# Three GraphSAGE layers with layer normalisation, mean edge aggregation and residual

A Trainium2 kernel in raw Bass, and a series of changes to it. Each change is traced through the code, then its result is given.

For each of three layers the kernel normalises node rows tile by tile, multiplies them by `Wr` as sums of high and low parts, then gathers source rows per edge tile, projects them, scans sums over edges with equal destination and adds the results into the node table. During layer 0 it also prepares the graph: it counts destinations with one-hot matmuls, sorts each edge tile by destination, and looks up each edge's destination count. SP issues the plain DMAs, Pool the masks, some splits and the indirect DMAs, PE the matmuls and transposes, and ACT and DVE the elementwise work. PSUM is eight tensors `bank[0]` to `bank[7]`, with `bank[2]` and `bank[3]` used for graph preparation, lookups and projections in turn. Each engine runs its own instruction stream, and explicit semaphores with counted waits order the engines, the ring slots and the banks.

## The inputs

The reference program's inputs, by name, type and shape:

~~~text
x: float32 [10000, 512]
src: int32 [5000]
dst: int32 [5000]
L0_gnn_Wp0: float32 [512, 512]
L0_gnn_bp0: float32 [512]
L0_gnn_Wl0: float32 [512, 512]
L0_gnn_bl0: float32 [512]
L0_gnn_Wr0: float32 [512, 512]
L0_gnn_g0: float32 [512]
L0_gnn_be0: float32 [512]
L0_gnn_Wp1: float32 [512, 512]
L0_gnn_bp1: float32 [512]
L0_gnn_Wl1: float32 [512, 512]
L0_gnn_bl1: float32 [512]
L0_gnn_Wr1: float32 [512, 512]
L0_gnn_g1: float32 [512]
L0_gnn_be1: float32 [512]
L0_gnn_Wp2: float32 [512, 512]
L0_gnn_bp2: float32 [512]
L0_gnn_Wl2: float32 [512, 512]
L0_gnn_bl2: float32 [512]
L0_gnn_Wr2: float32 [512, 512]
~~~

## The kernel

This version passes the check below. Parts that the changes do not touch are left out, as marked.

~~~python
from contextlib import ExitStack
import concourse.bass as bass
from concourse import mybir
P = 128
ALU = mybir.AluOpType
ACT = mybir.ActivationFunctionType
F32 = mybir.dt.float32
F32R = mybir.dt.float32r
BF16 = mybir.dt.bfloat16
I32 = mybir.dt.int32
EPS = 1e-5
LAYERS = 3
DMA = 16
CONSTS = 8
IN_RING = 8
XN_RING = 4
XT_RING = 3
OUT_RING = 4
RES_RING = 4
HOT_RING = 4
SORT_RING = 4
PLACE_RING = 3
STEP_RING = 4
ROW_CHUNKS = 4
GROUP = 4
AHEAD_RELU = 9
AHEAD_STATS = 8
AHEAD_MEAN = 7
AHEAD_STD = 6
AHEAD_XN = 5
AHEAD_TURN = 2
EDGE_TURNS_AT = 2
STEP_SPLIT_P = 8
STEP_SHIFT_P = 14
STEP_LOAD_L = 16
STEP_SPLIT_L = 30
STEP_LOAD_R = 2
STEP_SHIFT_COLS = 8
STEP_SPLIT_R = 12
STEP_ROWS_FLOAT = -5
STEP_LOAD_ROWS = -1
STEP_RANK = 2
STEP_SORT = 4
STEP_SORTED = 45
STEP_LOOKUP = 48
LOOKUPS = 2
STEP_SHARE = 71
def sage_kernel(nc, x_in, src_cols, dst_cols, dst_rows, weights, out):
    N, D = x_in.shape
    EDGE_TILES, EDGE_ROWS = dst_rows.shape
    K = D // P
    NODE_TILES = -(-N // P)
    LAST_ROWS = N - (NODE_TILES - 1) * P
    GROUPS = EDGE_TILES // GROUP
    GROUP_ROWS = GROUP * EDGE_ROWS
    PAD_NODE = NODE_TILES * P
    TABLE_ROWS = PAD_NODE + P
# ... lines 58 to 60 left out
    with ExitStack() as ctx:
        def sb(name, shape, dt):
            return ctx.enter_context(nc.sbuf_tensor(name, shape, dt))
        def sem(name):
            return ctx.enter_context(nc.semaphore(name))
        def sems(name, n):
            return [sem(f"{name}{i}") for i in range(n)]
        node_x = nc.dram_tensor("node_x", [PAD_NODE, D], F32).ap()
        node_z = nc.dram_tensor("node_z", [TABLE_ROWS, D], F32).ap()
        dst_table = nc.dram_tensor("dst_table", [EDGE_TILES, EDGE_ROWS], F32).ap()
        bank = [ctx.enter_context(nc.psum_tensor(f"bank{i}", [P, 512], F32)) for i in range(8)]
# ... lines 72 to 147 left out
        ones_done = sem("ones_done")
        pads_done = sem("pads_done")
        next_done = sem("next_done")
        spare_cleared = sem("spare_cleared")
        graph_loaded = sem("graph_loaded")
        rows_loaded = sem("rows_loaded")
        rows_float = sem("rows_float")
        rows_stored = sem("rows_stored")
        digits = sem("digits")
        hot_done = sem("hot_done")
# ... lines 158 to 162 left out
        reached_done = sem("reached_done")
        looked_up = sem("looked_up")
        count_read = sem("count_read")
        share_done = sem("share_done")
        row_loaded = sems("row_loaded", ROW_CHUNKS)
        keys_done = sem("keys_done")
        values_done = sem("values_done")
        placed = sem("placed")
        perm_done = sem("perm_done")
        number_b_done = sem("number_b_done")
        tile_sorted = sem("tile_sorted")
        row_sorted = sem("row_sorted")
        carry_done = sem("carry_done")
        order_steps = sem("order_steps")
        number_done = sem("number_done")
# ... lines 178 to 221 left out
        def turns(t, ring):
            return t // ring + 1
        def uses(count, ring, slot):
            return -(-(count - slot) // ring)
        def node_dma(l, t, ring):
            return DMA * (l * uses(NODE_TILES, ring, t % ring) + turns(t, ring))
        def edge_dma(l, t, ring):
            return DMA * (l * uses(EDGE_TILES, ring, t % ring) + turns(t, ring))
        def all_xn_stored(eng, l):
            for s in range(XN_RING):
                eng.wait_ge(n_xn_stored[s], DMA * (l + 1) * uses(NODE_TILES, XN_RING, s))
        def all_z_stored(eng, l):
            for s in range(OUT_RING):
                eng.wait_ge(n_stored[s], DMA * (l + 1) * uses(NODE_TILES, OUT_RING, s))
        def is_node(t):
            return 0 <= t < NODE_TILES
        def node_xt(buf, t):
            s = t % XT_RING
            return buf[1][:, s * K * P:(s + 1) * K * P]
        def edge_xt(buf, t):
            g, i = t // GROUP, t % GROUP
            return buf[g % 2][:].rearrange("p (k c) -> p k c", k=K)[:, :, i * EDGE_ROWS:(i + 1) * EDGE_ROWS]
        def edge_bank(t):
            return (t + NODE_TILES) % 2
        NODE_STEPS = range(-AHEAD_RELU, NODE_TILES + 1)
        block = ctx.enter_context(nc.Block())
        @block.sync
        def _(sp):
            def load_b(m, l):
                sp.dma_start(stage[:], weights[l]["W" + m].rearrange("(k p) n -> p k n", p=P)
                             ).then_inc(b_loaded, DMA)
            def load_r(l):
                for k in range(K):
                    sp.dma_start(stage[:, k, :], weights[l]["Wr"][k * P:(k + 1) * P, :]
                                 ).then_inc(r_loaded[k], DMA)
            def load_node(l, t):
                slot = t % IN_RING
                rows = LAST_ROWS if l == 0 and t == NODE_TILES - 1 else P
                if t >= IN_RING:
                    sp.wait_ge(n_xn, l * NODE_TILES + t - IN_RING + 1)
                source = x_in if l == 0 else node_z
                sp.dma_start(rows_in[0:rows, slot, :], source[t * P:t * P + rows, :]).then_inc(n_loaded[slot], DMA)
            def load_rows(c):
                tiles = EDGE_TILES // ROW_CHUNKS
                sp.wait_ge(rows_stored, DMA)
                sp.dma_start(dst_row[:, c * tiles:(c + 1) * tiles, :].rearrange("p t e -> p (t e)"),
                             dst_table[c * tiles:(c + 1) * tiles, :].rearrange("(a t) e -> a (t e)", a=1)
                             .to_broadcast([P, tiles * EDGE_ROWS])).then_inc(row_loaded[c], DMA)
            load_node(0, 0)
            load_r(0)
            for t in range(1, 4):
                load_node(0, t)
            sp.wait_ge(pads_done, 2)
            sp.dma_start(dst_i[0:EDGE_ROWS, :], dst_cols).then_inc(graph_loaded, DMA)
            sp.dma_start(src_i[0:EDGE_ROWS, :], src_cols).then_inc(graph_loaded, DMA)
            sp.dma_start(rows_i, dst_rows).then_inc(rows_loaded, DMA)
            sp.dma_start(bias_z[:], weights[0]["bl"].rearrange("(a n) -> a n", a=1).to_broadcast([P, D])
                         ).then_inc(bias_z_loaded, DMA)
            sp.dma_start(bias_p_stage[:], weights[0]["bp"]).then_inc(bias_p_loaded, DMA)
            for t in range(4, IN_RING):
                load_node(0, t)
            sp.wait_ge(spare_cleared, 1)
            sp.dma_start(node_z[PAD_NODE:TABLE_ROWS, :], rows_out[:, 0, :]).then_inc(n_stored[0], DMA)
            sp.dma_start(out[PAD_NODE:TABLE_ROWS, :], rows_out[:, 0, :]).then_inc(n_stored[0], DMA)
            for l in range(LAYERS):
                target = node_z if l + 1 < LAYERS else out
                if l:
                    sp.wait_ge(e_added, DMA * EDGE_TILES * l)
                    for t in range(IN_RING):
                        load_node(l, t)
                    sp.wait_ge(low_done["r"], K * (l + 1))
                    sp.wait_ge(shift_z_product, l)
                    load_b("p", l)
                for i in NODE_STEPS:
# ... lines 296 to 301 left out
                    t = i + 3
                    if l == LAYERS - 1 and is_node(t):
                        slot = t % RES_RING
                        rows = LAST_ROWS if t == NODE_TILES - 1 else P
                        if t >= RES_RING:
                            sp.wait_ge(n_out, l * NODE_TILES + t - RES_RING + 1)
                        sp.dma_start(residual[0:rows, slot, :], x_in[t * P:t * P + rows, :]
                                     ).then_inc(res_loaded[slot], DMA)
                    t = i + AHEAD_XN
                    if is_node(t):
                        slot = t % XN_RING
                        sp.wait_ge(n_xn, l * NODE_TILES + t + 1)
                        sp.dma_start(node_x[t * P:(t + 1) * P, :], xn[:, slot, :]).then_inc(n_xn_stored[slot], DMA)
                    t = i + AHEAD_XN + IN_RING
                    if t >= IN_RING and is_node(t):
                        load_node(l, t)
                    if l == 0 and i == STEP_ROWS_FLOAT:
                        sp.wait_ge(rows_float, 1)
                        sp.dma_start(dst_table, row_keys).then_inc(rows_stored, DMA)
                    if l == 0 and 0 <= i - STEP_LOAD_ROWS < ROW_CHUNKS:
                        load_rows(i - STEP_LOAD_ROWS)
                    if l == 0 and i == 1:
                        sp.wait_ge(low_done["r"], K)
                        load_b("p", 0)
                    if i == STEP_LOAD_L:
                        sp.wait_ge(low_done["p"], K * (l + 1))
                        if l:
                            sp.wait_ge(shift_p_product, l)
                        load_b("l", l)
                if l + 1 < LAYERS:
                    sp.wait_ge(low_done["l"], K * (l + 1))
                    sp.wait_ge(e_product, l * EDGE_TILES + STEP_LOAD_R)
                    load_r(l + 1)
                    for buf, name in ((gain, "g"), (shift, "be")):
                        sp.dma_start(buf[:], weights[l + 1][name]).then_inc(affine_loaded, DMA)
                    if l:
                        sp.wait_ge(bias_z_done, l)
# ... lines 339 to 348 left out
        def _(pool):
            G = nc.gpsimd
            def triangle(buf, compare, sign=1):
                G.affine_select(out=buf[:], in_=ones[:], compare_op=compare, fill=0.0, base=0,
                                pattern=[[sign, P]], channel_multiplier=-sign).then_inc(consts, 1)
            G.memset(eps[:], EPS).then_inc(consts, 1)
            G.memset(ones[:], 1.0).then_inc(ones_done, 1)
            pool.wait_ge(ones_done, 1)
            triangle(ident, ALU.is_equal)
            G.memset(dst_i[:], PAD_NODE).then_inc(pads_done, 1)
            G.memset(src_i[:], 0).then_inc(pads_done, 1)
            G.memset(continues[:], 1.0).then_inc(pads_done, 1)
            G.memset(in_order[:], 0.0).then_inc(pads_done, 1)
            G.memset(carry[:], 0.0).then_inc(pads_done, 1)
            G.iota(column_no[:], pattern=[[1, P]], base=0, channel_multiplier=0,
                   allow_small_or_imprecise_dtypes=True).then_inc(consts, 1)
            G.iota(spare_row[:], pattern=[[1, 1]], base=PAD_NODE, channel_multiplier=1,
# ... lines 366 to 368 left out
            G.iota(first_node[:], pattern=[[1, 1]], base=1, channel_multiplier=P,
                   allow_small_or_imprecise_dtypes=True).then_inc(consts, 1)
            G.affine_select(out=step_down[:], in_=ones[:], compare_op=ALU.is_equal, fill=0.0, base=-1,
                            pattern=[[1, P]], channel_multiplier=-1).then_inc(next_done, 1)
            G.affine_select(out=after[:], in_=ones[:], compare_op=ALU.is_equal, fill=0.0, base=1,
                            pattern=[[1, P]], channel_multiplier=-1).then_inc(consts, 1)
            G.memset(rows_out[:, 0, :], 0.0).then_inc(spare_cleared, 1)
            G.memset(rows_out[:, 1:OUT_RING, :], 0.0).then_inc(consts, 1)
            def split_l(l, k):
                pool.wait_ge(high_done["l"], K * l + k + 1)
                G.tensor_tensor(w_low["l"][:, k, :], stage[:, k, :], w_high["l"][:, k, :].bitcast(F32),
                                ALU.subtract).then_inc(low_done["l"], 1)
            def gather(l, t):
                slot = t % IN_RING
                if t >= IN_RING:
                    pool.wait_ge(e_turned, l * EDGE_TILES + t - IN_RING + 1)
                G.indirect_dma_start(
                    out=rows_in[:, slot, :], out_offset=None, in_=node_x,
                    in_offset=bass.IndirectOffsetOnAxis(ap=sorted_src[:, t:t + 1], axis=0)
                ).then_inc(e_gathered[slot], DMA)
            def add_rows(l, t):
                e = l * EDGE_TILES + t
                slot = t % OUT_RING
                pool.wait_ge(e_out, e + 1)
                if e:
                    pool.wait_ge(e_added, DMA * e)
                G.indirect_dma_start(
                    out=node_z if l + 1 < LAYERS else out,
                    out_offset=bass.IndirectOffsetOnAxis(ap=into_i[:, t:t + 1], axis=0),
                    in_=rows_out[:, slot, :], in_offset=None, compute_op=ALU.add
                ).then_inc(e_added, DMA)
            pool.wait_ge(consts, CONSTS)
            def count_masks(t):
                if t == 0:
                    pool.wait_ge(digits, 5)
                if t >= HOT_RING:
                    pool.wait_ge(counted, t - HOT_RING + 1)
                for a, digit in enumerate((hi_f, lo_f)):
                    last = G.tensor_scalar(hot[:, t % HOT_RING, a, :], column_no[:], digit[:, t:t + 1], None,
                                           ALU.is_equal)
                last.then_inc(hot_done, 1)
            def order_mask(t):
                pool.wait_ge(placed, t + 1)
                if t >= SORT_RING:
                    pool.wait_ge(tile_sorted, t - SORT_RING + 1)
                G.tensor_scalar(perm[0:EDGE_ROWS, t % SORT_RING, :], column_no[0:EDGE_ROWS, 0:EDGE_ROWS],
                                place[0:EDGE_ROWS, t:t + 1], None, ALU.is_equal).then_inc(perm_done, 1)
            def reach_mask(t):
                if t >= STEP_RING:
                    pool.wait_ge(looked_up, t - STEP_RING + 1)
                G.tensor_scalar(reached[:, t % STEP_RING, :], dst_row[:, t, :], first_node[:], None, ALU.is_ge
                                ).then_inc(reached_done, 1)
            for t in range(EDGE_TILES + 2):
                if t < EDGE_TILES:
                    count_masks(t)
                if 0 <= t - 2 < EDGE_TILES:
                    order_mask(t - 2)
            for k in range(K):
                split_l(0, k)
            pool.wait_ge(row_sorted, EDGE_TILES)
            for t in range(EDGE_TILES):
                reach_mask(t)
            for l in range(LAYERS):
                if 0 < l < LAYERS - 1:
                    for k in range(K):
                        split_l(l, k)
                if l == LAYERS - 1:
                    pool.wait_ge(bias_z_done, l)
                    for t in range(NODE_TILES):
                        slot = t % RES_RING
                        pool.wait_ge(res_loaded[slot], DMA * turns(t, RES_RING))
                        G.tensor_tensor(residual[:, slot, :], residual[:, slot, :], bias_z[:], ALU.add
                                        ).then_inc(res_done, 1)
                        if 0 <= t - STEP_SPLIT_L - 2 < K:
                            split_l(l, t - STEP_SPLIT_L - 2)
                if l == 0:
                    pool.wait_ge(src_ready, 1)
                all_xn_stored(pool, l)
                for t in range(2 * IN_RING):
                    gather(l, t)
                if l == 0:
                    pool.wait_ge(into_ready, 1)
                    pool.wait_ge(n_stored[0], 2 * DMA)
                for s in range(EDGE_TILES):
                    if s + 2 * IN_RING < EDGE_TILES:
                        gather(l, s + 2 * IN_RING)
                    if s == 1:
                        pool.wait_ge(n_stored[0], DMA * ((l + 1) * uses(NODE_TILES, OUT_RING, 0) + 2))
                        for q in range(1, OUT_RING):
                            pool.wait_ge(n_stored[q], DMA * (l + 1) * uses(NODE_TILES, OUT_RING, q))
                    if s >= 1:
                        add_rows(l, s - 1)
                add_rows(l, EDGE_TILES - 1)
        @block.tensor
        def _(pe):
            pe.wait_ge(consts, CONSTS)
            def node_turn(l, t):
                n = l * NODE_TILES + t
                pe.wait_ge(n_xn, n + 1)
                if n >= 2:
                    pe.wait_ge(n_xt_low, n - 1)
                for k in range(K):
                    last = nc.tensor.transpose(bank[t % 2][:, k * P:(k + 1) * P],
                                               xn[:, t % XN_RING, k * P:(k + 1) * P], ident[:])
                last.then_inc(n_turned, 1)
            def node_product(l, t):
# ... lines 475 to 479 left out
                for k in range(K):
                    if t == 0:
                        pe.wait_ge(low_done["r"], K * l + k + 1)
                    psum = bank[4 + t % 4][:]
                    nc.tensor.matmul(psum, low[:, k, :], w_high["r"][:, k, :], start=(k == 0), stop=False)
                    nc.tensor.matmul(psum, high[:, k, :], w_low["r"][:, k, :], start=False, stop=False)
                    last = nc.tensor.matmul(psum, high[:, k, :], w_high["r"][:, k, :],
                                            start=False, stop=(k == K - 1))
                last.then_inc(n_product, 1)
            def count(t):
                pe.wait_ge(hot_done, t + 1)
                nc.tensor.matmul(bank[2][:, 0:P], hot[:, t % HOT_RING, 0, :], hot[:, t % HOT_RING, 1, :],
                                 start=(t == 0), stop=(t == EDGE_TILES - 1)).then_inc(counted, 1)
            def sort(t):
# ... lines 494 to 497 left out
                if t >= 1:
                    pe.wait_ge(row_sorted, t)
                order = perm[0:EDGE_ROWS, t % SORT_RING, :]
                nc.tensor.matmul(bank[3][0:EDGE_ROWS, P + 4 * t:P + 4 * t + 4], order, values[0:EDGE_ROWS, t, :],
                                 start=True, stop=True)
                for a in range(2):
                    last = nc.tensor.matmul(bank[3][:, 0:EDGE_ROWS], number_b[0:EDGE_ROWS, t % PLACE_RING, a, :],
                                            order, start=(a == 0), stop=(a == 1))
                last.then_inc(tile_sorted, 1)
            def next_and_steps():
                pe.wait_ge(number_done, 1)
                pe.wait_ge(counts_copied, 1)
                nc.tensor.matmul(bank[2][0:EDGE_ROWS, P:P + EDGE_TILES], after[0:EDGE_ROWS, 0:EDGE_ROWS],
                                 sorted_number[0:EDGE_ROWS, :], start=True, stop=True).then_inc(next_product, 1)
                pe.wait_ge(steps_made, 1)
                pe.wait_ge(row_sorted, EDGE_TILES)
                nc.tensor.matmul(bank[3][:, 0:P], step_down[:], counts, start=True, stop=True
                                 ).then_inc(steps_product, 1)
            def lookup(t):
                pe.wait_ge(reached_done, t + 1)
                if t == 0:
                    pe.wait_ge(steps_copied, 1)
                    pe.wait_ge(into_ready, 1)
                if t >= 2:
                    pe.wait_ge(count_read, t - 1)
                for a in range(2):
                    last = nc.tensor.matmul(bank[2 + t % 2][0:EDGE_ROWS, 0:P], reached[:, t % STEP_RING, :],
                                            steps_b[:, a, :], start=(a == 0), stop=(a == 1))
                last.then_inc(looked_up, 1)
            def shift_p(l):
                pe.wait_ge(b_loaded, DMA * (2 * l + 1))
                pe.wait_ge(affine_loaded, 2 * DMA * l)
                for m in range(K):
                    for k in range(K):
                        last = nc.tensor.matmul(bank[2][:, m:m + 1], stage[:, k, m * P:(m + 1) * P],
                                                shift[:, k:k + 1], start=(k == 0), stop=(k == K - 1))
                last.then_inc(shift_p_product, 1)
            def shift_z(l):
                pe.wait_ge(shift_cols_done, l)
                pe.wait_ge(e_h_pre, EDGE_TILES * l)
                for k in range(K):
                    pe.wait_ge(r_loaded[k], DMA * (l + 1))
                    last = nc.tensor.matmul(bank[3][:], shift_cols[:, k, :], stage[:, k, :],
                                            start=(k == 0), stop=(k == K - 1))
                last.then_inc(shift_z_product, 1)
            def edge_turn(l, t):
# ... lines 544 to 549 left out
                for k in range(K):
                    last = nc.tensor.transpose(bank[edge_bank(t)][:, k * P:(k + 1) * P],
                                               rows_in[:, t % IN_RING, k * P:(k + 1) * P], ident[:])
                last.then_inc(e_turned, 1)
            def project(l, g, m):
# ... lines 555 to 563 left out
                for k in range(K):
                    nc.tensor.matmul(psum, w_high["p"][:, k, cols], low[:, k, :], start=(k == 0), stop=False)
                    nc.tensor.matmul(psum, w_high["p"][:, k, cols], high[:, k, :], start=False, stop=False)
                    last = nc.tensor.matmul(psum, w_low["p"][:, k, cols], high[:, k, :],
                                            start=False, stop=(k == K - 1))
                last.then_inc(e_projected, 1)
            def edge_product(l, t):
# ... lines 571 to 580 left out
                for m in range(K):
                    high, low = h_high[:, g % 2, m, rows], h_low[:, g % 2, m, rows]
                    nc.tensor.matmul(psum, low, w_high["l"][:, m, :], start=(m == 0), stop=False)
                    nc.tensor.matmul(psum, high, w_low["l"][:, m, :], start=False, stop=False)
                    last = nc.tensor.matmul(psum, high, w_high["l"][:, m, :], start=False, stop=(m == K - 1))
                last.then_inc(e_product, 1)
            for l in range(LAYERS):
                for i in NODE_STEPS:
# ... lines 589 to 596 left out
                    if l == 0 and i == STEP_SORTED + 1:
                        next_and_steps()
                    if l == 0 and STEP_LOOKUP <= i < STEP_LOOKUP + EDGE_TILES // LOOKUPS:
                        for q in range(LOOKUPS):
                            lookup((i - STEP_LOOKUP) * LOOKUPS + q)
                    if l and i == STEP_SHIFT_P:
                        shift_p(l)
# ... lines 604 to 620 left out
        def _(act):
            S = nc.scalar
            act.wait_ge(consts, CONSTS)
            def high_r(l, k):
                act.wait_ge(r_loaded[k], DMA * (l + 1))
                if l:
                    act.wait_ge(affine_loaded, 2 * DMA * l)
                    act.wait_ge(n_product, NODE_TILES * l)
                S.activation(w_high["r"][:, k, :], stage[:, k, :], ACT.Identity,
                             scale=gain[:, k:k + 1] if l else 1.0).then_inc(high_done["r"], 1)
            def high_p(l, k):
                act.wait_ge(b_loaded, DMA * (2 * l + 1))
                S.activation(w_high["p"][:, k, :], stage[:, k, :], ACT.Identity,
                             scale=gain[:, k:k + 1] if l else 1.0).then_inc(high_done["p"], 1)
            def high_l(l, k):
                act.wait_ge(b_loaded, DMA * (2 * l + 2))
                S.activation(w_high["l"][:, k, :], stage[:, k, :], ACT.Identity).then_inc(high_done["l"], 1)
            def node_xt_high(l, t):
                n = l * NODE_TILES + t
                act.wait_ge(n_turned, n + 1)
                if n >= XT_RING:
                    act.wait_ge(n_product, n - XT_RING + 1)
                S.activation(node_xt(xt_high, t), bank[t % 2][:], ACT.Identity if l else ACT.Relu
                             ).then_inc(n_xt_high, 1)
            def node_relu(l, t):
                slot = t % IN_RING
                act.wait_ge(n_loaded[slot], node_dma(l, t, IN_RING))
                S.activation(rows_in[:, slot, :], rows_in[:, slot, :], ACT.Relu).then_inc(n_relu, 1)
            def node_std(l, t):
                slot = t % IN_RING
                act.wait_ge(n_mean, l * NODE_TILES + t + 1)
                S.activation(std[:, slot:slot + 1], mean[:, slot, 1:2], ACT.Sqrt, bias=eps[:]).then_inc(n_std, 1)
            def node_norm(l, t):
                n = l * NODE_TILES + t
                slot, to = t % IN_RING, t % XN_RING
                act.wait_ge(n_off, n + 1)
                if t >= XN_RING:
                    act.wait_ge(n_xn_stored[to], node_dma(l, t - XN_RING, XN_RING))
                    act.wait_ge(n_turned, n - XN_RING + 1)
                S.activation(xn[:, to, :], rows_in[:, slot, :], ACT.Identity, bias=off[:, slot:slot + 1],
                             scale=rstd[:, slot:slot + 1]).then_inc(n_xn, 1)
            def edge_xt_high(l, t):
                e, g = l * EDGE_TILES + t, t // GROUP
                act.wait_ge(e_turned, e + 1)
                if t == GROUP:
                    act.wait_ge(n_product, NODE_TILES * (l + 1))
                if g >= 2 and t % GROUP == 0:
                    act.wait_ge(e_projected, l * EDGE_TILES + (g - 1) * GROUP)
                S.activation(edge_xt(xt_high, t),
                             bank[edge_bank(t)][:].rearrange("p (k m) -> p k m", k=K)[:, :, 0:EDGE_ROWS],
                             ACT.Identity if l else ACT.Relu).then_inc(e_xt_high, 1)
            def h_high_of(l, g, m):
                act.wait_ge(e_h_sum, l * EDGE_TILES + g * GROUP + m + 1)
                if g >= 2 and m == 0:
                    act.wait_ge(e_product, l * EDGE_TILES + (g - 1) * GROUP)
                S.activation(h_high[:, g % 2, m, :], h_pre[:, m % 2, :], ACT.Identity).then_inc(e_h_high, 1)
            def number_b_of(t):
                if t == 0:
                    act.wait_ge(values_done, 4)
                if t >= PLACE_RING:
                    act.wait_ge(tile_sorted, t - PLACE_RING + 1)
                for a in range(2):
                    last = S.activation(number_b[0:EDGE_ROWS, t % PLACE_RING, a, :], ones[0:EDGE_ROWS, :],
                                        ACT.Identity, scale=number[0:EDGE_ROWS, a, t:t + 1])
                last.then_inc(number_b_done, 1)
            def sorted_row(t):
                act.wait_ge(tile_sorted, t + 1)
                S.activation(dst_row[:, t, :], bank[3][:, 0:EDGE_ROWS], ACT.Identity).then_inc(row_sorted, 1)
            def edge_out(l, t):
                e, slot = l * EDGE_TILES + t, t % OUT_RING
# ... lines 691 to 739 left out
        def _(dve):
            V = nc.vector
            dve.wait_ge(consts, CONSTS)
            def low_of(m, l, k):
                dve.wait_ge(high_done[m], K * l + k + 1)
                V.scalar_tensor_tensor(out=w_low[m][:, k, :], in0=stage[:, k, :],
                                       scalar=gain[:, k:k + 1] if l else 1.0,
                                       in1=w_high[m][:, k, :].bitcast(F32), op0=ALU.mult, op1=ALU.subtract
                                       ).then_inc(low_done[m], 1)
            def node_xt_low(l, t):
                dve.wait_ge(n_xt_high, l * NODE_TILES + t + 1)
                high, low = node_xt(xt_high, t).bitcast(F32), node_xt(xt_low, t)
                if l == 0:
                    last = V.scalar_tensor_tensor(out=low, in0=bank[t % 2][:], scalar=0.0, in1=high,
                                                  op0=ALU.max, op1=ALU.subtract)
                else:
                    last = V.tensor_tensor(low, bank[t % 2][:], high, ALU.subtract)
                last.then_inc(n_xt_low, 1)
            def node_stats(l, t):
                slot = t % IN_RING
                if l:
                    dve.wait_ge(n_relu, (l - 1) * NODE_TILES + t + 1)
                else:
                    dve.wait_ge(n_loaded[slot], node_dma(l, t, IN_RING))
                V.bn_stats(stats[:, slot, :], rows_in[:, slot, :]).then_inc(n_stats, 1)
            def node_mean(l, t):
                slot = t % IN_RING
                dve.wait_ge(n_stats, l * NODE_TILES + t + 1)
                V.bn_aggr(mean[:, slot, :], stats[:, slot, :]).then_inc(n_mean, 1)
            def node_rstd(l, t):
                slot = t % IN_RING
                dve.wait_ge(n_std, l * NODE_TILES + t + 1)
                V.reciprocal(rstd[:, slot:slot + 1], std[:, slot:slot + 1]).then_inc(n_rstd, 1)
            def node_off(l, t):
                slot = t % IN_RING
                dve.wait_ge(n_rstd, l * NODE_TILES + t + 1)
                V.scalar_tensor_tensor(out=off[:, slot:slot + 1], in0=mean[:, slot, 0:1], scalar=-1.0,
                                       in1=rstd[:, slot:slot + 1], op0=ALU.mult, op1=ALU.mult).then_inc(n_off, 1)
            def node_out(l, t):
                n, slot = l * NODE_TILES + t, t % OUT_RING
                dve.wait_ge(n_product, n + 1)
                if t >= OUT_RING:
                    dve.wait_ge(n_stored[slot], node_dma(l, t - OUT_RING, OUT_RING) + (2 * DMA if slot == 0 else 0))
                elif l == 0 and slot == 0:
                    dve.wait_ge(n_stored[0], 2 * DMA)
                if l == 0 and t == 0:
                    dve.wait_ge(bias_z_loaded, DMA)
                if l == LAYERS - 1:
                    dve.wait_ge(res_done, t + 1)
                    V.tensor_tensor(rows_out[:, slot, :], bank[4 + t % 4][:], residual[:, t % RES_RING, :], ALU.add
                                    ).then_inc(n_out, 1)
                else:
                    V.tensor_tensor(rows_out[:, slot, :], bank[4 + t % 4][:], bias_z[:], ALU.add).then_inc(n_out, 1)
            def keys_along_rows():
                dve.wait_ge(rows_loaded, DMA)
                V.tensor_copy(rows_f, rows_i).then_inc(keys_done, 1)
                dve.wait_ge(keys_done, 1)
                V.scalar_tensor_tensor(out=row_keys, in0=rows_f, scalar=float(P),
                                       in1=column_no[0:EDGE_TILES, 0:EDGE_ROWS], op0=ALU.mult, op1=ALU.add
                                       ).then_inc(rows_float, 1)
            def graph_digits():
                dve.wait_ge(graph_loaded, 2 * DMA)
                dve.wait_ge(pads_done, 5)
                V.tensor_copy(dst_f[:], dst_i[:]).then_inc(digits, 1)
                V.tensor_scalar(hi_i[:], dst_i[:], 7, None, ALU.arith_shift_right).then_inc(digits, 1)
                for a, (i, mask) in enumerate(((src_i, (P - 1) * P), (src_i, P - 1), (dst_i, (P - 1) * P), (dst_i, P - 1))):
                    last = V.tensor_scalar(part_i[:, a, :], i[:], mask, None, ALU.bitwise_and)
                last.then_inc(digits, 1)
                dve.wait_ge(digits, 3)
                V.tensor_copy(hi_f[:], hi_i[:]).then_inc(digits, 1)
                V.tensor_copy(lo_f[:], part_i[:, 3, :]).then_inc(digits, 1)
                V.tensor_copy(number[:, 0, :], part_i[:, 2, :]).then_inc(digits, 1)
                for a in range(3):
                    last = V.tensor_copy(values[:, :, a], part_i[:, a, :])
                last.then_inc(values_done, 1)
                dve.wait_ge(digits, 6)
                V.tensor_scalar(number[:, 1, :], lo_f[:], 1.0, None, ALU.add).then_inc(values_done, 1)
                V.tensor_scalar(key_f[:], dst_f[:], float(P), partition_no[:], ALU.mult, ALU.add).then_inc(values_done, 1)
                dve.wait_ge(values_done, 3)
                V.tensor_copy(values[:, :, 3], number[:, 1, :]).then_inc(values_done, 1)
            def rank(t):
                dve.wait_ge(row_loaded[t // (EDGE_TILES // ROW_CHUNKS)], DMA)
                V.scalar_tensor_tensor(out=unused[0:EDGE_ROWS, 0, 0:EDGE_ROWS], in0=dst_row[0:EDGE_ROWS, t, :],
                                       scalar=key_f[0:EDGE_ROWS, t:t + 1], in1=ones[0:EDGE_ROWS, 0:EDGE_ROWS],
                                       op0=ALU.is_lt, op1=ALU.mult, accum_out=place[0:EDGE_ROWS, t:t + 1]
                                       ).then_inc(placed, 1)
            def carry_of(t):
                dve.wait_ge(row_sorted, t + 1)
                V.tensor_tensor(carry[:, t, 1:EDGE_ROWS], dst_row[:, t, 1:EDGE_ROWS], dst_row[:, t, 0:EDGE_ROWS - 1],
                                ALU.is_equal).then_inc(carry_done, 1)
            def make_steps():
                dve.wait_ge(next_done, 1)
                V.tensor_tensor(step_down[:], ident[:], step_down[:], ALU.subtract).then_inc(steps_made, 1)
            def edges_in_order():
# ... lines 834 to 840 left out
                V.tensor_tensor(sorted_src_f[:], in_order[:, :, 0], in_order[:, :, 1], ALU.add).then_inc(order_steps, 1)
                V.tensor_scalar(sorted_lo[:], in_order[:, :, 3], -1.0, None, ALU.add).then_inc(order_steps, 1)
                dve.wait_ge(order_steps, 3)
                V.tensor_copy(sorted_src[:], sorted_src_f[:]).then_inc(src_ready, 1)
# ... lines 845 to 847 left out
            def places():
                dve.wait_ge(next_product, 1)
                V.tensor_tensor(continues[0:EDGE_ROWS, :], bank[2][0:EDGE_ROWS, P:P + EDGE_TILES],
                                sorted_number[0:EDGE_ROWS, :], ALU.is_equal).then_inc(order_steps, 1)
                dve.wait_ge(steps_product, 1)
                V.tensor_copy(count_steps, bank[3][:, 0:P]).then_inc(order_steps, 1)
                dve.wait_ge(order_steps, 6)
                V.scalar_tensor_tensor(out=moved[:], in0=to_spare[:], scalar=1.0, in1=continues[:], op0=ALU.add,
                                       op1=ALU.mult).then_inc(order_steps, 1)
                V.tensor_copy(steps_i[0], count_steps).then_inc(order_steps, 1)
                dve.wait_ge(order_steps, 8)
                V.scalar_tensor_tensor(out=into_f[:], in0=sorted_number[:], scalar=-1.0, in1=moved[:], op0=ALU.add,
                                       op1=ALU.add).then_inc(order_steps, 1)
                V.tensor_scalar(steps_i[1], steps_i[0], P - 1, None, ALU.bitwise_and).then_inc(order_steps, 1)
                dve.wait_ge(order_steps, 10)
                V.tensor_copy(into_i[:], into_f[:]).then_inc(into_ready, 1)
                V.tensor_copy(steps_lo_f, steps_i[1]).then_inc(order_steps, 1)
                dve.wait_ge(order_steps, 11)
                V.tensor_tensor(steps_b[:, 0, :], count_steps, steps_lo_f, ALU.subtract)
                V.tensor_copy(steps_b[:, 1, :], steps_lo_f).then_inc(steps_copied, 1)
            def read_count(t):
                dve.wait_ge(looked_up, t + 1)
                V.scalar_tensor_tensor(out=unused[0:EDGE_ROWS, t % LOOKUPS, :], in0=column_no[0:EDGE_ROWS, :],
                                       scalar=sorted_lo[0:EDGE_ROWS, t:t + 1], in1=bank[2 + t % 2][0:EDGE_ROWS, 0:P],
                                       op0=ALU.is_equal, op1=ALU.mult, accum_out=edge_count[0:EDGE_ROWS, t:t + 1]
                                       ).then_inc(count_read, 1)
            def shift_columns(l):
                dve.wait_ge(affine_loaded, 2 * DMA * l)
                for k in range(K):
                    last = V.tensor_scalar(shift_cols[:, k, :], ones[:], shift[:, k:k + 1], None, ALU.mult)
                last.then_inc(shift_cols_done, 1)
            def bias_p_of(l):
                dve.wait_ge(bias_p_loaded, DMA * (l + 1))
                if l:
                    dve.wait_ge(shift_p_product, l)
                    V.tensor_tensor(bias_p[:], bank[2][:, 0:K], bias_p_stage[:], ALU.add).then_inc(bias_p_done, 1)
                else:
                    V.tensor_copy(bias_p[:], bias_p_stage[:]).then_inc(bias_p_done, 1)
            def bias_z_of(l):
                dve.wait_ge(bias_z_loaded, DMA * (l + 1))
                dve.wait_ge(shift_z_product, l)
                V.tensor_tensor(bias_z[:], bank[3][:], bias_z_stage[:], ALU.add).then_inc(bias_z_done, 1)
# ... lines 890 to 899 left out
            def h_pre_of(l, g, m):
                h = l * EDGE_TILES + g * GROUP + m
                dve.wait_ge(e_projected, h + 1)
                if l == 0 and g == 0 and m == 0:
                    dve.wait_ge(bias_p_done, 1)
                V.tensor_scalar(h_pre[:, m % 2, :], bank[2 + m % 2][:, 0:GROUP_ROWS], bias_p[:, m:m + 1], 0.0,
                                ALU.add, ALU.max).then_inc(e_h_pre, 1)
            def h_sum_of(l, g, m):
                h = l * EDGE_TILES + g * GROUP + m
                dve.wait_ge(e_h_pre, h + 1)
                if h == 0:
                    dve.wait_ge(carry_done, EDGE_TILES)
                V.tensor_tensor_scan(h_pre[:, m % 2, :],
                                     carry[:, g * GROUP:(g + 1) * GROUP, :].rearrange("p t e -> p (t e)"),
                                     h_pre[:, m % 2, :], 0.0, ALU.mult, ALU.add).then_inc(e_h_sum, 1)
            def h_low_of(l, g, m):
                dve.wait_ge(e_h_high, l * EDGE_TILES + g * GROUP + m + 1)
                V.tensor_tensor(h_low[:, g % 2, m, :], h_pre[:, m % 2, :], h_high[:, g % 2, m, :].bitcast(F32),
                                ALU.subtract).then_inc(e_h_low, 1)
            for l in range(LAYERS):
                if l:
                    bias_z_of(l)
                for i in NODE_STEPS:
# ... lines 923 to 943 left out
                    if l == 0 and 0 <= i - STEP_SORT - 2 < EDGE_TILES:
                        carry_of(i - STEP_SORT - 2)
                    if l == 0 and i == STEP_SORTED:
                        edges_in_order()
                    if l == 0 and i == STEP_SORTED + 2:
                        places()
                    if l == 0 and STEP_LOOKUP <= i - 1 < STEP_LOOKUP + EDGE_TILES // LOOKUPS:
                        for q in range(LOOKUPS):
                            read_count((i - 1 - STEP_LOOKUP) * LOOKUPS + q)
                    if 0 <= i - STEP_SPLIT_P < K:
                        low_of("p", l, i - STEP_SPLIT_P)
                    if i == STEP_SHIFT_P:
                        bias_p_of(l)
                    if l == 0 and i == STEP_SHARE:
                        dve.wait_ge(count_read, EDGE_TILES)
                        V.reciprocal(share[0:EDGE_ROWS, :], edge_count[0:EDGE_ROWS, :]).then_inc(share_done, 1)
                    if 0 <= i - (NODE_TILES - EDGE_TURNS_AT) < EDGE_TURNS_AT:
# ... lines 961 to 980 left out
def kernel(**inputs):
# ... lines 982 to 986 left out
    def given(name, a):
        a = np.ascontiguousarray(a)
        arrays[name] = a
        return nc.dram_tensor(name, a.shape, mybir.dt.from_np(a.dtype), kind="ExternalInput").ap()
    def columns(a, rows):
        return np.asarray(a).reshape(-1, rows).T
# ... lines 993 to 1012 left out
    out = nc.dram_tensor("out", [padded, inputs["x"].shape[1]], F32, kind="ExternalOutput").ap()
# ... lines 1014 to 1017 left out
~~~

## The check

Each version is built for the chip and then run in the instruction-level simulator with its race detector on. The run must end, and the outputs must be finite and agree with the reference within bounds. A version can fail by a data race (a PSUM bank conflict among them), a semaphore race, a deadlock, NaN or inf, wrong values, a read of memory that it has not written, or a refusal by the build. The simulator fills memory that was never written with NaN and refuses most reads of bytes that still belong to an earlier tile.

## Change 1, to the kernel above

This one passes the check and is taken as given; a later change starts from it.

~~~diff
--- before.py
+++ after.py
@@ -274,7 +274,7 @@
             sp.wait_ge(pads_done, 2)
             sp.dma_start(dst_i[0:EDGE_ROWS, :], dst_cols).then_inc(graph_loaded, DMA)
             sp.dma_start(src_i[0:EDGE_ROWS, :], src_cols).then_inc(graph_loaded, DMA)
-            sp.dma_start(rows_i, dst_rows).then_inc(rows_loaded, DMA)
+            sp.dma_start(rows_i[:], dst_rows).then_inc(rows_loaded, DMA)
             sp.dma_start(bias_z[:], weights[0]["bl"].rearrange("(a n) -> a n", a=1).to_broadcast([P, D])
                          ).then_inc(bias_z_loaded, DMA)
             sp.dma_start(bias_p_stage[:], weights[0]["bp"]).then_inc(bias_p_loaded, DMA)
@@ -317,7 +317,7 @@
                         load_node(l, t)
                     if l == 0 and i == STEP_ROWS_FLOAT:
                         sp.wait_ge(rows_float, 1)
-                        sp.dma_start(dst_table, row_keys).then_inc(rows_stored, DMA)
+                        sp.dma_start(dst_table, row_keys[:]).then_inc(rows_stored, DMA)
                     if l == 0 and 0 <= i - STEP_LOAD_ROWS < ROW_CHUNKS:
                         load_rows(i - STEP_LOAD_ROWS)
                     if l == 0 and i == 1:
@@ -413,6 +413,10 @@
                     pool.wait_ge(tile_sorted, t - SORT_RING + 1)
                 G.tensor_scalar(perm[0:EDGE_ROWS, t % SORT_RING, :], column_no[0:EDGE_ROWS, 0:EDGE_ROWS],
                                 place[0:EDGE_ROWS, t:t + 1], None, ALU.is_equal).then_inc(perm_done, 1)
+            def carry_of(t):
+                pool.wait_ge(row_sorted, t + 1)
+                G.tensor_tensor(carry[:, t, 1:EDGE_ROWS], dst_row[:, t, 1:EDGE_ROWS], dst_row[:, t, 0:EDGE_ROWS - 1],
+                                ALU.is_equal).then_inc(carry_done, 1)
             def reach_mask(t):
                 if t >= STEP_RING:
                     pool.wait_ge(looked_up, t - STEP_RING + 1)
~~~

## Change 2, on top of change 1

~~~diff
--- before.py
+++ after.py
@@ -413,10 +413,6 @@
                     pool.wait_ge(tile_sorted, t - SORT_RING + 1)
                 G.tensor_scalar(perm[0:EDGE_ROWS, t % SORT_RING, :], column_no[0:EDGE_ROWS, 0:EDGE_ROWS],
                                 place[0:EDGE_ROWS, t:t + 1], None, ALU.is_equal).then_inc(perm_done, 1)
-            def carry_of(t):
-                pool.wait_ge(row_sorted, t + 1)
-                G.tensor_tensor(carry[:, t, 1:EDGE_ROWS], dst_row[:, t, 1:EDGE_ROWS], dst_row[:, t, 0:EDGE_ROWS - 1],
-                                ALU.is_equal).then_inc(carry_done, 1)
             def reach_mask(t):
                 if t >= STEP_RING:
                     pool.wait_ge(looked_up, t - STEP_RING + 1)
@@ -522,10 +518,11 @@
                 if t == 0:
                     pe.wait_ge(steps_copied, 1)
                     pe.wait_ge(into_ready, 1)
-                if t >= 2:
-                    pe.wait_ge(count_read, t - 1)
+                step, q = t // LOOKUPS, t % LOOKUPS
+                if step >= 2:
+                    pe.wait_ge(count_read, (step - 1) * LOOKUPS)
                 for a in range(2):
-                    last = nc.tensor.matmul(bank[2 + t % 2][0:EDGE_ROWS, 0:P], reached[:, t % STEP_RING, :],
+                    last = nc.tensor.matmul(bank[2 + step % 2][0:EDGE_ROWS, q * P:(q + 1) * P], reached[:, t % STEP_RING, :],
                                             steps_b[:, a, :], start=(a == 0), stop=(a == 1))
                 last.then_inc(looked_up, 1)
             def shift_p(l):
@@ -870,9 +867,11 @@
                 V.tensor_tensor(steps_b[:, 0, :], count_steps, steps_lo_f, ALU.subtract)
                 V.tensor_copy(steps_b[:, 1, :], steps_lo_f).then_inc(steps_copied, 1)
             def read_count(t):
-                dve.wait_ge(looked_up, t + 1)
-                V.scalar_tensor_tensor(out=unused[0:EDGE_ROWS, t % LOOKUPS, :], in0=column_no[0:EDGE_ROWS, :],
-                                       scalar=sorted_lo[0:EDGE_ROWS, t:t + 1], in1=bank[2 + t % 2][0:EDGE_ROWS, 0:P],
+                step, q = t // LOOKUPS, t % LOOKUPS
+                dve.wait_ge(looked_up, (step + 1) * LOOKUPS)
+                V.scalar_tensor_tensor(out=unused[0:EDGE_ROWS, q, :], in0=column_no[0:EDGE_ROWS, :],
+                                       scalar=sorted_lo[0:EDGE_ROWS, t:t + 1],
+                                       in1=bank[2 + step % 2][0:EDGE_ROWS, q * P:(q + 1) * P],
                                        op0=ALU.is_equal, op1=ALU.mult, accum_out=edge_count[0:EDGE_ROWS, t:t + 1]
                                        ).then_inc(count_read, 1)
             def shift_columns(l):
~~~

The change removes the Pool block's `carry_of` and makes `lookup` and `read_count` work in steps of `LOOKUPS` tiles, one bank per step with a column range per tile. Two things are to be checked: whether `lookup` writes a bank only after every earlier use of it has been read, and whether `read_count` reads a bank only when all of its step's matmuls have finished.

`lookup` sets `step, q = t // LOOKUPS, t % LOOKUPS` with `LOOKUPS = 2`, so tiles 2s and 2s+1 go to `bank[2 + step % 2]` at columns 0:128 and 128:256 of its 512. That bank's previous step is s-2, whose last tile is 2s-3. `pe.wait_ge(count_read, (step - 1) * LOOKUPS)` asks for 2s-2 reads, which are tiles 0 to 2s-3. Steps 0 and 1 stand behind the waits at `t == 0`: `steps_copied` is built on the read of `bank[3]` into `count_steps`, and `into_ready` on the read of `bank[2]` into `continues`. For the readers before those, PE has by then passed the waits of `next_and_steps` on `number_done`, `counts_copied` and `row_sorted`. Each bank is written after its readers.

`read_count` waits with `dve.wait_ge(looked_up, (step + 1) * LOOKUPS)`. Each tile's last matmul adds one, and matmuls complete in program order, so 2s+2 means both tiles are in. Bank and columns match on both sides. The `start` of tile 2s+1 clears written bits over the bank but not data, as the Trainium skill's page "PSUM — Partial Sum Buffer" states; tile 2s's group is closed by then, so its counts stand. The removed Pool `carry_of` had no caller.

Verdict: it passes the check.

Result: the version passed the check.

## Change 3, on top of change 2

~~~diff
--- before.py
+++ after.py
@@ -274,7 +274,7 @@
             sp.wait_ge(pads_done, 2)
             sp.dma_start(dst_i[0:EDGE_ROWS, :], dst_cols).then_inc(graph_loaded, DMA)
             sp.dma_start(src_i[0:EDGE_ROWS, :], src_cols).then_inc(graph_loaded, DMA)
-            sp.dma_start(rows_i[:], dst_rows).then_inc(rows_loaded, DMA)
+            sp.dma_start(rows_i, dst_rows).then_inc(rows_loaded, DMA)
             sp.dma_start(bias_z[:], weights[0]["bl"].rearrange("(a n) -> a n", a=1).to_broadcast([P, D])
                          ).then_inc(bias_z_loaded, DMA)
             sp.dma_start(bias_p_stage[:], weights[0]["bp"]).then_inc(bias_p_loaded, DMA)
@@ -317,7 +317,7 @@
                         load_node(l, t)
                     if l == 0 and i == STEP_ROWS_FLOAT:
                         sp.wait_ge(rows_float, 1)
-                        sp.dma_start(dst_table, row_keys[:]).then_inc(rows_stored, DMA)
+                        sp.dma_start(dst_table, row_keys).then_inc(rows_stored, DMA)
                     if l == 0 and 0 <= i - STEP_LOAD_ROWS < ROW_CHUNKS:
                         load_rows(i - STEP_LOAD_ROWS)
                     if l == 0 and i == 1:
@@ -793,14 +793,13 @@
                     V.tensor_tensor(rows_out[:, slot, :], bank[4 + t % 4][:], bias_z[:], ALU.add).then_inc(n_out, 1)
             def keys_along_rows():
                 dve.wait_ge(rows_loaded, DMA)
-                V.tensor_copy(rows_f, rows_i).then_inc(keys_done, 1)
+                V.tensor_copy(rows_f[:], rows_i[:]).then_inc(keys_done, 1)
                 dve.wait_ge(keys_done, 1)
-                V.scalar_tensor_tensor(out=row_keys, in0=rows_f, scalar=float(P),
+                V.scalar_tensor_tensor(out=row_keys[:], in0=rows_f[:], scalar=float(P),
                                        in1=column_no[0:EDGE_TILES, 0:EDGE_ROWS], op0=ALU.mult, op1=ALU.add
                                        ).then_inc(rows_float, 1)
             def graph_digits():
                 dve.wait_ge(graph_loaded, 2 * DMA)
-                dve.wait_ge(pads_done, 5)
                 V.tensor_copy(dst_f[:], dst_i[:]).then_inc(digits, 1)
                 V.tensor_scalar(hi_i[:], dst_i[:], 7, None, ALU.arith_shift_right).then_inc(digits, 1)
                 for a, (i, mask) in enumerate(((src_i, (P - 1) * P), (src_i, P - 1), (dst_i, (P - 1) * P), (dst_i, P - 1))):
~~~

The change drops `[:]` from two DMAs, adds it in `keys_along_rows`, and removes the `pads_done` wait from `graph_digits`. Two things are to be checked: whether Pool's memsets of `continues`, `in_order` and `carry` are still ordered before the Vector engine's writes to those buffers, and whether `graph_loaded` orders the full reads of `dst_i` and `src_i` after both their memsets and their loads.

Pool issues the memsets of `dst_i`, `src_i`, `continues`, `in_order` and `carry` in that order, after only two of its increments of `consts`, those for `eps` and `ident`. The iota of `column_no` and the increments after it stand behind the `carry` memset. The Vector block opens with `dve.wait_ge(consts, CONSTS)`, and `CONSTS = 8`, so that wait needs Pool instructions issued after all five memsets. By the Trainium skill's page "GPSIMD Engine Reference", a core starts an instruction when its share of the one before is finished, and an instruction completes when all eight cores are done. A later increment therefore implies that the memsets are complete, and every Vector write to `continues`, `in_order` and `carry` follows them.

For `dst_i` and `src_i`, SP issues both loads after `sp.wait_ge(pads_done, 2)`, and the first two increments are those two memsets. Each load adds `DMA`, and `graph_digits` waits for `2 * DMA`, the full count of both. Its reads over all partitions find loaded rows and padded rows. The `[:]` spellings select every element of the same buffers.

Verdict: it passes the check.

Result: the version passed the check.

## Change 4, to the kernel above

~~~diff
--- before.py
+++ after.py
@@ -518,10 +518,11 @@
                 if t == 0:
                     pe.wait_ge(steps_copied, 1)
                     pe.wait_ge(into_ready, 1)
-                if t >= 2:
-                    pe.wait_ge(count_read, t - 1)
+                step, q = t // LOOKUPS, t % LOOKUPS
+                if step >= 2:
+                    pe.wait_ge(count_read, (step - 1) * LOOKUPS)
                 for a in range(2):
-                    last = nc.tensor.matmul(bank[2 + t % 2][0:EDGE_ROWS, 0:P], reached[:, t % STEP_RING, :],
+                    last = nc.tensor.matmul(bank[2 + step % 2][0:EDGE_ROWS, q * P:(q + 1) * P], reached[:, t % STEP_RING, :],
                                             steps_b[:, a, :], start=(a == 0), stop=(a == 1))
                 last.then_inc(looked_up, 1)
             def shift_p(l):
~~~

The change makes `lookup` choose its bank by step of `LOOKUPS` tiles and its columns by place in the step, and adjusts its `count_read` wait, leaving `read_count` as printed. Two things are to be checked: whether `read_count` reads for each tile the bank and columns that `lookup` wrote for it, and whether the two engines stay apart on `bank[2]` and `bank[3]`.

With `LOOKUPS = 2`, `lookup(0)` and `lookup(1)` are step 0 and write `bank[2]` at columns 0:128 and 128:256; `lookup(2)` and `lookup(3)` are step 1 and write `bank[3]` at the same two ranges. `read_count(t)` still takes `bank[2 + t % 2][0:EDGE_ROWS, 0:P]`. For tile 0 that matches, but for tile 1 it names `bank[3]` columns 0:128, where tile 1's product never lands. That is a value fault, and outputs are compared only after the race detector has seen this same read.

`read_count(1)` waits for `looked_up` of 2, which says that tiles 0 and 1 are finished, both in `bank[2]`. It runs in the Vector pass `i = STEP_LOOKUP + 1`, the pass in which PE issues `lookup(2)` and `lookup(3)`. Their `count_read` wait is under `if step >= 2`, so at step 1 they wait for `reached_done` of 3 and 4 and for no read. PE's writes and the Vector read then meet in `bank[3]` on partitions 0:`EDGE_ROWS`, unordered. The Trainium skill's page "PSUM — Partial Sum Buffer" counts this as a collision even at disjoint columns, so the fault holds on the chip too.

Verdict: it fails with a data race.

Result: the version failed with a data race.

~~~text
PsumBankConflict: PSUM bank conflict (core 0): DVE READ(bank3) and the earlier PE WRITE(bank3) both use PSUM bank 3, partitions 0-31, and nothing orders them: the earlier instruction is PE instruction #978 and engine DVE is only synchronized with PE instructions through #962. Two engines may not access one 2048-byte PSUM bank within the same 32-partition quadrant at the same time, reads included and whether or not their bytes overlap (here partitions 0-124 on PE and 0-124 on DVE): the bank is one single-ported RAM per partition and the hardware does not arbitrate. On trn2 the NEFF runs to completion and NRT reports TRAINIUM_NC_ERROR_TYPE_PSUM_COLLISION (NRT_EXEC_COMPLETED_WITH_ERR, code 1004), a colliding read can return corrupted data and a colliding Activation or DVE write is mostly dropped; measured for every pairing of a PE write, an Activation read or write and a DVE read or write in one block, clean across quadrants and across banks. Order the two with a semaphore wait, or put them on different banks. (neuron-cc's scheduler fences such pairs, in a pass concourse does not run; Tile serializes the accesses to each PSUM bank.)
[cut]
~~~
